# A change to a kernel

A Trainium2 kernel in Tile. Each change is traced through the code before it is run; then its result is given, and at the end why.

## The inputs

The reference program's inputs, by name, type and shape:

~~~text
x: float32 [32, 128, 128]
ctx_1024: float32 [32, 77, 128]
mask_Bx1xSxS2_ff1: float32 [32, 1, 128, 77]
L0_attn_Wq: float32 [128, 128]
L0_attn_Wk: float32 [128, 128]
L0_attn_Wv: float32 [128, 128]
L0_attn_Wo: float32 [128, 128]
L0_attn_gn_weight: float32 [128]
L0_attn_gn_bias: float32 [128]
L0_xattn_wq_w: float32 [128, 128]
L0_xattn_wq_b: float32 [128]
L0_xattn_wk_w: float32 [128, 128]
L0_xattn_wk_b: float32 [128]
L0_xattn_wv_w: float32 [128, 128]
L0_xattn_wv_b: float32 [128]
L0_xattn_wo_w: float32 [128, 128]
L0_xattn_wo_b: float32 [128]
L0_ffn_ln1_g: float32 [128]
L0_ffn_ln1_b: float32 [128]
L0_ffn_attn_w: float32 [128, 128]
L0_ffn_ln2_g: float32 [128]
L0_ffn_ln2_b: float32 [128]
L0_ffn_gate_w: float32 [8, 128]
L0_ffn_gate_proj: float32 [8, 512, 128]
L0_ffn_up_proj: float32 [8, 512, 128]
L0_ffn_down_proj: float32 [8, 128, 512]
L1_attn_W_write: float32 [128, 128]
L1_attn_W_read: float32 [128, 128]
L1_attn_decay: float32 []
L1_attn_log_alpha: float32 []
L1_xattn_Wq: float32 [128, 128]
L1_xattn_Wk: float32 [128, 128]
L1_xattn_Wv: float32 [128, 128]
L1_xattn_Wp: float32 [128, 128]
L1_xattn_bp: float32 [128]
L1_xattn_lq1: float32 [4]
L1_xattn_lk1: float32 [4]
L1_xattn_lq2: float32 [4]
L1_xattn_lk2: float32 [4]
L1_xattn_subln_w: float32 [8]
L1_ffn_Wg: float32 [8, 128]
L1_ffn_W1: float32 [8, 256, 128]
L1_ffn_W2: float32 [8, 128, 256]
L1_ffn_W3: float32 [8, 256, 128]
~~~

## The kernel

This version passes the check below. Parts that the changes do not touch are left out, as marked.

~~~python
import math
from contextlib import ExitStack
import numpy as np
import concourse.bass as bass
import concourse.tile as tile
from concourse import mybir
from concourse._compat import with_exitstack
F32 = mybir.dt.float32
I32 = mybir.dt.int32
U32 = mybir.dt.uint32
AF = mybir.ActivationFunctionType
ALU = mybir.AluOpType
AX = mybir.AxisListType
P = 128
B, S, D = 32, 128, 128
S2 = 78
G = 4
NG = B // G
NE = 8
CAP = B * S // NE
I0, I1 = 512, 256
STEPS = 16
DX = D + NE
KT = 26
HALF = 16
NT = 2 * HALF + NE - 1
WROW = 2 * I0 + (I0 // P) * D
# ... lines 28 to 30 left out
WMATS = [
    "L0_attn_Wq", "L0_attn_Wk", "L0_attn_Wv", "L0_attn_Wo",
    "L0_xattn_wq_w", "L0_xattn_wk_w", "L0_xattn_wo_w", "L0_ffn_attn_w",
    "L1_attn_W_write", "L1_attn_W_read",
    "L1_xattn_Wq", "L1_xattn_Wk", "L1_xattn_Wp",
# ... lines 36 to 42 left out
def shape_constants():
# ... lines 44 to 47 left out
    cols["before"] = (p[:, None] < p[None, :]) * 1.0
    cols["blk16"] = (p[:, None] // 16 == p[None, :] // 16) / 16.0
    cols["lag"] = np.maximum(p[None, :] - 1 - p[:, None], 0)
    cols["parity"] = np.broadcast_to(
# ... lines 52 to 63 left out
    cols["iota8"] = np.broadcast_to(np.arange(NE)[None, :], (P, NE))
    cols["iota32"] = np.broadcast_to(np.arange(32)[None, :], (P, 32))
    cols["before16"] = (p[:, None] // 16 == p[None, :] // 16) & (p[:, None] < p[None, :])
    cols["lower16"] = (p[:, None] // 16 < p[None, :] // 16) / 16.0
    cols["tile_no"] = np.broadcast_to(np.arange(NT)[None, :], (P, NT))
    cols["quad"] = p[:, None] // 32 == np.arange(4)[None, :]
    cols["token"] = p[:, None] + P * (2 * np.arange(16)[None, None, :] + np.arange(2)[None, :, None]).reshape(1, B)
    cols["eps"] = np.full((P, 1), EPS)
    at, parts, n = {}, [], 0
    for name, v in cols.items():
        v = np.asarray(v, np.float32)
        at[name] = (n, n + v.shape[1])
        parts.append(v)
# ... lines 77 to 82 left out
def search_steps():
# ... lines 84 to 87 left out
    return np.ascontiguousarray(np.broadcast_to(steps.reshape(1, -1), (P, 3 * STEPS)).astype(np.int32))
@with_exitstack
def kernel_body(ctx: ExitStack, tc: tile.TileContext, a: dict, at: dict):
    nc = tc.nc
    cp = ctx.enter_context(tc.tile_pool(name="const", bufs=1))
    st = ctx.enter_context(tc.tile_pool(name="stream", bufs=2))
    wk = ctx.enter_context(tc.tile_pool(name="work", bufs=2))
    sm = ctx.enter_context(tc.tile_pool(name="small", bufs=4))
# ... lines 96 to 102 left out
    def bank3(name):
        return bank(name).rearrange("p (b f) -> p b f", b=G)
    cst = cp.tile(list(a["consts"].shape), F32, name="cst")
    nc.sync.dma_start(cst, a["consts"])
    wm = cp.tile([P, len(WMATS), P], F32, name="wm")
    nc.sync.dma_start(wm, a["wmats"])
    vec = cp.tile([P, len(VECS)], F32, name="vec")
# ... lines 110 to 112 left out
    def w_(name):
        return wm[:, WMATS.index(name), :]
# ... lines 115 to 118 left out
    dmat = cp.tile([P, 8, P], F32, name="dmat")
    wv = cp.tile([P, 2, P], F32, name="wv")
    rows = cp.tile([P, 2, P], F32, name="rows")
    lam_in = cp.tile([P, 4, 4], F32, name="lam_in")
    router = cp.tile([P, 2, NE], F32, name="router")
# ... lines 124 to 144 stand in the diff
    nc.sync.dma_start(lam_in, a["lams"])
    nc.sync.dma_start(router, a["router"])
    halves = range(B // HALF)
    table = a["experts0"].rearrange("e p w -> (e p) w")
# ... lines 149 to 155 stand in the diff
        done = []
        for j in range(0, NT, G):
            n = min(G, NT - j)
            done.append(nc.sync.dma_start(xslot[i][j * P : (j + n) * P, :].rearrange("(j p) d -> p j d", p=P), zero[:, :n, :]))
        cleared.append(done)
    pick = [cp.tile([P, 2, NE, HALF], F32, name=f"pick{i}") for i in halves]
    share = [cp.tile([P, HALF, 2], F32, name=f"share{i}") for i in halves]
    place = [cp.tile([P, 2, HALF], I32, name=f"place{i}") for i in halves]
    which = [cp.tile([P, NT], I32, name=f"which{i}") for i in halves]
    score = cp.tile([P, 2, NE, B // 2], F32, name="score")
    xrow = dr.tile([B * S, DX], F32, name="xrow")
    total = dr.tile([B * S, D], F32, name="total")
    slots = dr.tile([NE * CAP], I32, name="slots")
    steps = cp.tile([P, STEPS, 3], I32, name="steps")
    nc.sync.dma_start(steps, a["steps"].rearrange("p (n k) -> p n k", k=3))
    gam = cp.tile([P, 1], F32, name="gam")
    nc.scalar.activation(gam, v_("decay"), AF.Sigmoid)
    lgam = cp.tile([P, 1], F32, name="lgam")
    nc.scalar.activation(lgam, gam, AF.Ln)
    mem = cp.tile([P, P], F32, name="mem")
    nc.scalar.activation(mem, c_("lag"), AF.Exp, scale=lgam)
    nc.vector.tensor_mul(mem, mem, c_("before"))
    alpha = cp.tile([P, 1], F32, name="alpha")
    nc.scalar.activation(alpha, v_("log_alpha"), AF.Exp)
    lprod = cp.tile([P, 2, 4], F32, name="lprod")
    lpair = lam_in.rearrange("p (m t) j -> p m t j", t=2)
    nc.vector.tensor_mul(lprod, lpair[:, :, 0, :], lpair[:, :, 1, :])
    lsum = cp.tile([P, 2], F32, name="lsum")
    nc.vector.tensor_reduce(lsum, lprod, AX.X, ALU.add)
    lexp = cp.tile([P, 2], F32, name="lexp")
    nc.scalar.activation(lexp, lsum, AF.Exp)
    lam = cp.tile([P, 1], F32, name="lam")
    nc.vector.tensor_scalar(lam, lexp[:, 0:1], lexp[:, 1:2], LAMBDA_INIT, ALU.subtract, ALU.add)
    subw = cp.tile([P, 1], F32, name="subw")
    nc.vector.tensor_scalar(subw, v_("subln"), 1.0 - LAMBDA_INIT, None, ALU.mult)
    nlam = cp.tile([P, 1], F32, name="nlam")
    nc.vector.tensor_scalar(nlam, lam, -1.0, None, ALU.mult)
    wp1 = cp.tile([P, P], F32, name="wp1")
    nc.vector.tensor_scalar(wp1, w_("L1_xattn_Wp"), subw, None, ALU.mult)
    pbias = bank("pbias")[:, :P]
    nc.tensor.matmul(pbias, lhsT=v_("L0_xattn_wv_b").broadcast_to([P, P]), rhs=w_("L0_xattn_wo_w"), start=True, stop=True)
    nc.vector.tensor_add(rows[:, 0, :], rows[:, 0, :], pbias)
    def rsqrt(var, n, name):
        r = sm.tile([P, n], F32, tag=f"rs{n}", name=name)
        nc.scalar.activation(r, var, AF.Sqrt, bias=c_("eps"))
        nc.vector.reciprocal(r, r)
        return r
    def layernorm(out, x, name, apply="vector"):
        bs = sm.tile([P, G, 6], F32, tag="bst", name=f"bs_{name}")
        mv = sm.tile([P, G, 2], F32, tag="bmv", name=f"mv_{name}")
        for b in range(G):
            nc.vector.bn_stats(bs[:, b, :], x[:, b, :])
            nc.vector.bn_aggr(mv[:, b, :], bs[:, b, :])
        r = rsqrt(mv[:, :, 1], G, f"r_{name}")
        if apply == "scalar":
            nb = sm.tile([P, G], F32, tag="lnb", name=f"nb_{name}")
            nc.vector.scalar_tensor_tensor(nb, mv[:, :, 0], -1.0, r, ALU.mult, ALU.mult)
            for b in range(G):
                nc.scalar.activation(out[:, b, :], x[:, b, :], AF.Identity, bias=nb[:, b : b + 1], scale=r[:, b : b + 1])
# ... lines 215 to 219 left out
    def transposed(x, name, scale=None, bias=None, out=None, width=D):
        pt = bank3(f"pt_{name}")
        for b in range(G):
            nc.tensor.transpose(pt[:, b, :], x[:, b, :width], ident)
        if out is None:
            out = wk.tile([P, G, S], F32, tag="xT", bufs=3, name=f"xT_{name}")
        if scale is None and bias is None:
            nc.scalar.copy(out, pt)
        else:
            nc.scalar.activation(
                out, pt, AF.Identity, bias=0.0 if bias is None else bias, scale=1.0 if scale is None else scale
            )
        return out
    def per_tile(xT, weight, name):
        po = bank3(f"po_{name}")
        for b in range(G):
            nc.tensor.matmul(po[:, b, :], lhsT=xT[:, b, :], rhs=weight, start=True, stop=True)
        return po
    def new_x(name, tag="xn", bufs=3):
        return st.tile([P, G, D], F32, tag=tag, bufs=bufs, name=name)
# ... lines 240 to 265 stand in the diff
                qT[:, b0 : b0 + 2, :].unsqueeze(2).broadcast_to([P, 2, 2, S]),
                c_("qmask").unsqueeze(1).unsqueeze(3).broadcast_to([P, 2, 2, S]),
                ALU.mult,
            )
            pscs = [pair("rsc") for _ in range(2)]
            for i in range(2):
                for p in range(4):
                    pr = slice(32 * p, 32 * p + 32)
                    nc.tensor.matmul(
                        pscs[p // 2][:, p % 2, i * 256 : i * 256 + 256],
                        lhsT=kT[pr, b0 + i, :],
                        rhs=qm[pr, i, :, :],
# ... lines 278 to 281 left out
            for k in range(2):
                rt = wk.tile([P, 2, 2, 2 * S], F32, tag="pT", bufs=3, name="rt")
                nc.vector.tensor_mul(
                    rt,
                    pscs[k].rearrange("p k (b f) -> p k b f", b=2),
                    dmat[:, 4 * k : 4 * k + 4, :]
                    .rearrange("p (k h) s -> p k (h s)", k=2)
                    .unsqueeze(2)
# ... lines 290 to 311 stand in the diff
            pm[:, : 2 * G], lhsT=c_("blk16"), rhs=mv.rearrange("p b t -> p (b t)"), start=True, stop=True
        )
        gm = sm.tile([P, G, 2], F32, tag="gm", name="gm")
        nc.vector.tensor_copy(gm, pm[:, : 2 * G].rearrange("p (b t) -> p b t", t=2))
        dv = sm.tile([P, G], F32, tag="dv", name="dv")
# ... lines 317 to 321 left out
        nc.vector.tensor_add(var, pd2[:, :G], gm[:, :, 1])
        r = rsqrt(var, G, "gn_r")
        sc = sm.tile([P, G], F32, tag="gsc", name="gsc")
        nc.vector.tensor_scalar(sc, r, v_("L0_attn_gn_weight"), None, ALU.mult)
# ... lines 326 to 338 stand in the diff
        pv = bank("pvc")[:, : 3 * P].rearrange("p (t d) -> p t d", t=3)
        for t in range(3):
            nc.tensor.matmul(
                pv[: 4 * KT, t, :],
                lhsT=c4[:, b].rearrange("p h k -> p (h k)")[:, t::3],
                rhs=wv[:, layer, :],
# ... lines 345 to 351 stand in the diff
    def attend(chunk, vb, num, den):
        for out, lhs in ((num, vb), (den, vmask)):
            for t in range(3):
                for j in range(4):
                    js = slice(32 * j, 32 * j + 32)
                    nc.tensor.matmul(
                        out[js, :],
                        lhsT=lhs[: 4 * KT, t, js],
                        rhs=chunk(j, t),
                        start=(t == 0),
# ... lines 362 to 369 stand in the diff
        qT = wk.tile([P, G, S], F32, tag="qT", name="cqT")
        nc.scalar.activation(
# ... lines 372 to 380 stand in the diff
            nc.gpsimd.tensor_tensor(
                km,
                kT[:, b, :].unsqueeze(1).broadcast_to([P, 4, S2]),
                c_("kmask0").unsqueeze(2).broadcast_to([P, 4, S2]),
                ALU.mult,
            )
            ph = wk.tile([P, 16, S2], F32, tag="prob", bufs=3, name="prob0")
            pscs = [pair("csc") for _ in range(2)]
            for r in range(4):
                rr = slice(32 * r, 32 * r + 32)
                nc.tensor.matmul(
                    pscs[r // 2][:, r % 2, : 4 * S2], lhsT=qT[rr, b, :], rhs=km[rr, :, :], start=True, stop=True
                )
            for k in range(2):
                nc.vector.tensor_mul(
                    ph[:, 8 * k : 8 * k + 8, :].rearrange("p (r h) k -> p r h k", r=2),
                    pscs[k][:, :, : 4 * S2].rearrange("p r (h k) -> p r h k", h=4),
                    mk[:, b, :].unsqueeze(1).unsqueeze(1).broadcast_to([P, 2, 4, S2]),
                )
            z = wk.tile([P, 16, S2], F32, tag="prob", bufs=3, name="z")
            nc.vector.tensor_scalar(z, ph, 0.0, NEG_INF, ALU.is_equal, ALU.mult)
            nc.gpsimd.tensor_tensor(ph, ph, z, ALU.add)
            mx = sm.tile([P, 16], F32, tag="mx", name="mx0")
            nc.vector.tensor_reduce(mx, ph, AX.X, ALU.max)
            nc.gpsimd.tensor_tensor(ph, ph, mx.unsqueeze(2).broadcast_to([P, 16, S2]), ALU.subtract)
            return ph
        def reads(b, ph):
# ... lines 408 to 421 left out
            acc = bank3("pav0")
            attend(lambda j, t: pT[: 4 * KT, j // 2, j % 2, t, :], vbs[b], acc[:, 0, :], acc[:, 1, :])
            rd = wk.tile([P, S], F32, tag="rd", name="rd0")
            nc.vector.reciprocal(rd, acc[:, 1, :])
            nc.vector.tensor_mul(oT[:, b, :], acc[:, 0, :], rd)
        pr = weights(0)
        for b in range(G):
            yield
# ... lines 430 to 436 stand in the diff
        nc.vector.tensor_add(xb, po, xb)
        x2 = new_x(f"x2_{g}", tag="x2", bufs=2)
        layernorm(x2, xb, "l0x")
        return x2
    sent = [[] for _ in halves]
    z2s = {}
    def route(g, x2):
# ... lines 444 to 449 stand in the diff
        nc.vector.tensor_add(h, po, x2)
# ... lines 451 to 456 stand in the diff
        pl = bank("pl")[:, : G * NE].rearrange("p (b e) -> p b e", e=NE)
        for b in range(G):
            nc.tensor.matmul(pl[:, b, :], lhsT=tT[:, b, :], rhs=router[:, 0, :], start=True, stop=True)
        lg = sm.tile([P, G, NE], F32, tag="lg", name="lg")
        nc.vector.tensor_copy(lg, pl)
        tv = sm.tile([P, G, NE], F32, tag="tv", name="tv")
        ti = sm.tile([P, G, NE], U32, tag="ti", name="ti")
        for b in range(G):
            nc.vector.max(tv[:, b, :], lg[:, b, :])
            nc.vector.max_index(ti[:, b, :], tv[:, b, :], lg[:, b, :])
        tf = sm.tile([P, G, 2], F32, tag="tf", name="tf")
        nc.vector.tensor_copy(tf, ti[:, :, 0:2])
        ew = share[half][:, at0 : at0 + G, :]
        nc.vector.tensor_sub(ew, tv[:, :, 0:2], tv[:, :, 0:1].broadcast_to([P, G, 2]))
        nc.scalar.activation(ew, ew, AF.Exp)
        dn = sm.tile([P, G], F32, tag="dn", name="dn")
        nc.vector.tensor_add(dn, ew[:, :, 0], ew[:, :, 1])
        nc.vector.reciprocal(dn, dn)
        nc.vector.tensor_mul(ew, ew, dn.unsqueeze(2).broadcast_to([P, G, 2]))
        for k in range(2):
            nc.vector.tensor_tensor(
                pick[half][:, k, :, at0 : at0 + G],
                c_("iota8").unsqueeze(2).broadcast_to([P, NE, G]),
                tf[:, :, k].unsqueeze(1).broadcast_to([P, NE, G]),
                ALU.is_equal,
            )
    def dispatch(half):
        sel = wk.tile([P, NE, HALF], F32, tag="sel", bufs=1, name="sel")
        nc.vector.tensor_add(sel, pick[half][:, 0], pick[half][:, 1])
# ... lines 486 to 488 left out
        nc.vector.tensor_tensor_scan(rank, ones, pt, 0.0, ALU.mult, ALU.add)
# ... lines 490 to 493 left out
        full = sm.tile([P, 1], I32, tag="full", bufs=1, name="full")
        nc.vector.tensor_scalar(full, po[:, 1:2], 16.0, 127.0, ALU.mult, ALU.add)
# ... lines 496 to 502 left out
        nc.vector.tensor_scalar(off, first_tile, float(P), po[:, 0:1], ALU.mult, ALU.add)
        nc.vector.tensor_scalar(rank, rank, off, -1.0, ALU.add, ALU.add)
# ... lines 505 to 507 left out
        for k in range(2):
            nc.vector.tensor_mul(sel, pick[half][:, k], spot)
            with nc.allow_low_precision(reason="one term is a whole number and the others are zero"):
                nc.vector.tensor_reduce(place[half][:, k, :], sel.rearrange("p e b -> p b e"), AX.X, ALU.add)
# ... lines 512 to 517 left out
        nc.vector.tensor_scalar(which[half], pw, float(P * (NE - 1)), c_("token")[:, 0:1], ALU.min, ALU.add)
        for b in range(HALF):
            for k in range(2):
                put = nc.gpsimd.indirect_dma_start(
                    out=xslot[half],
                    out_offset=bass.IndirectOffsetOnAxis(ap=place[half][:, k, b : b + 1].bitcast(U32), axis=0),
                    in_=z2s[(half * HALF + b) // G][:, b % G, :],
                    in_offset=None,
                )
                after(put, cleared[half])
                for other in sent[half]:
                    tc.declare_no_dep(put.ins, other.ins, reason="no two choices share a slot")
                sent[half].append(put)
            if b % 4 == 3:
                yield
    def sorted_experts(half):
        yield from dispatch(half)
        done = []
        for j0 in range(0, NT, G):
            n = min(G, NT - j0)
            xs = wk.tile([P, G, D], F32, tag="ye", bufs=3, name="xs0")
            get = nc.sync.dma_start(xs[:, :n, :], xslot[half][j0 * P : (j0 + n) * P, :].rearrange("(j p) d -> p j d", p=P))
            after(get, sent[half])
            pt = bank3("pt_xs")
            for j in range(n):
                nc.tensor.transpose(pt[:, j, :], xs[:, j, :], ident)
            xT = wk.tile([P, G, S], F32, tag="tT", bufs=2, name="tT0")
# ... lines 545 to 552 stand in the diff
                    out_offset=None,
                    in_=table,
                    in_offset=bass.IndirectOffsetOnAxis(ap=which[half][:, j0 + j : j0 + j + 1].bitcast(U32), axis=0),
                )
                pg, pu = bank("pg"), bank("pu")
                for i, po in enumerate((pg, pu)):
# ... lines 559 to 561 left out
                            po[:, cs], lhsT=w[:, i * I0 + c * P : i * I0 + (c + 1) * P], rhs=xT[:, j, :], start=True, stop=True
                        )
                sg = wk.tile([P, I0], F32, tag="t2", bufs=4, name="sg")
                nc.scalar.activation(sg, pg, AF.Silu)
# ... lines 566 to 585 stand in the diff
            for k in range(2):
                nc.gpsimd.indirect_dma_start(
                    out=both[:, k, :],
                    out_offset=None,
                    in_=yslot[half],
                    in_offset=bass.IndirectOffsetOnAxis(ap=place[half][:, k, at0 + b : at0 + b + 1].bitcast(U32), axis=0),
                )
            for k in range(2):
# ... lines 594 to 600 stand in the diff
        xT = wk.tile([P, G, S + 1], F32, tag="xTm", bufs=1, name="xTm")
        nc.gpsimd.memset(xT[:, :, 0:1], 0.0)
        transposed(x3, "mem", out=xT[:, :, 1:])
        pv = per_tile(xT[:, :, 1:], w_("L1_attn_W_write"), "mv")
        v = wk.tile([P, G, D], F32, tag="t2", bufs=4, name="mval")
        nc.scalar.copy(v, pv)
        pm = bank3("pm")
        for b in range(G):
# ... lines 609 to 614 stand in the diff
        rT = wk.tile([P, G, S], F32, tag="xT", bufs=3, name="rT")
        nc.scalar.copy(rT, pr)
        po = per_tile(rT, w_("L1_attn_W_read"), "mr")
# ... lines 618 to 634 stand in the diff
        kms = [wk.tile([P, 2, 8, S2], F32, tag="prob", bufs=3, name="km1") for _ in range(2)]
        km = [kms[b // 2][:, b % 2] for b in range(G)]
        for b in range(G):
            nc.gpsimd.tensor_tensor(
                km[b],
                kT[:, b, :].unsqueeze(1).broadcast_to([P, 8, S2]),
                c_("kmask1").unsqueeze(2).broadcast_to([P, 8, S2]),
                ALU.mult,
            )
        vbs = [values(c4, b, 1) for b in range(G)]
        mx = wk.tile([P, 4, G, 2, 4], F32, tag="mx1", name="mx1")
        for b in range(G):
            for k in range(2):
                pscs = [pair("dsc") for _ in range(2)]
                for w in range(4):
                    rr = slice(32 * w, 32 * w + 32)
                    nc.tensor.matmul(
                        pscs[w // 2][:, w % 2, : 4 * S2],
                        lhsT=qT[rr, b, :],
# ... lines 654 to 657 left out
                for m in range(2):
                    nc.vector.tensor_reduce(
                        mx[:, 2 * m : 2 * m + 2, b, k, :],
                        pscs[m][:, :, : 4 * S2].rearrange("p r (h k) -> p r h k", h=4),
# ... lines 662 to 664 left out
            yield
# ... lines 666 to 669 left out
        def weights(b):
            pTs = [wk.tile([P, 2, 2, 3, S], F32, tag="pT", bufs=3, name="pT1") for _ in range(2)]
            for k in range(2):
                pts = [pair("dst") for _ in range(2)]
                fold = c_("fold")[:, (2 * b + k) * 4 * KT : (2 * b + k + 1) * 4 * KT]
                for t in range(3):
                    for w in range(4):
                        rr = slice(32 * w, 32 * w + 32)
                        nc.tensor.matmul(
                            pts[w // 2][: 4 * KT, w % 2, t * S : (t + 1) * S],
                            lhsT=km[b][rr, 4 * k : 4 * k + 4, :].rearrange("p h k -> p (h k)")[:, t::3],
                            rhs=qT[rr, b, :],
# ... lines 682 to 701 left out
        def reads(b, pTs):
            acc = bank("pav1").rearrange("p (m n s) -> p m n s", m=2, n=2)
            for m in range(2):
                attend(
                    lambda j, t: pTs[m][: 4 * KT, j % 2, j // 2, t, :], vbs[b], acc[:, m, 0, :], acc[:, m, 1, :]
                )
            rd = wk.tile([P, 2, S], F32, tag="rd2", name="rd1")
            nc.vector.reciprocal(rd, acc[:, :, 1, :])
            nc.vector.tensor_mul(rd, acc[:, :, 0, :], rd)
            nc.vector.scalar_tensor_tensor(oT[:, b, :], rd[:, 1, :], nlam, rd[:, 0, :], ALU.mult, ALU.add)
# ... lines 712 to 717 stand in the diff
        nc.tensor.matmul(ps2, lhsT=c_("blk8"), rhs=sq.rearrange("p b s -> p (b s)"), start=True, stop=True)
        rms = wk.tile([P, G * S], F32, tag="t2", bufs=4, name="rms")
# ... lines 720 to 732 stand in the diff
            nc.tensor.matmul(pl[:, b, :], lhsT=x5T[:, b, :], rhs=router[:, 1, :], start=True, stop=True)
        nc.vector.tensor_copy(both[:, :, D:], pl)
        nc.vector.tensor_copy(
            score[:, :, :, g * G // 2 : (g + 1) * G // 2].rearrange("p j e i -> p i j e"),
# ... lines 737 to 739 left out
        nc.sync.dma_start(xrow[rows_g, :].rearrange("(b s) d -> s b d", s=S), both)
        nc.sync.dma_start(total[rows_g, :].rearrange("(b s) d -> s b d", s=S), x5)
    tk = None
    def small(shape, dtype, name, bufs=1):
        return tk.tile(shape, dtype, tag=name, bufs=bufs, name=name)
# ... lines 745 to 748 left out
    def choose():
        pt = bank3("pt_score")
        for j in range(2):
            nc.tensor.transpose(pt[:, j, :], score[:, j, :, :].rearrange("p e i -> p (e i)"), ident)
        sT = wk.tile([P, 2 * P], F32, tag="qT", name="sT")
        nc.vector.tensor_copy(sT, pt[:, 0:2, :].rearrange("p j s -> p (j s)"))
        enough = CAP / 16 - 1 / 32
        def count(out, op, scalar, total):
            nc.vector.tensor_scalar(out, sT, scalar, None, op, ALU.add, accum_out=total)
        hit = wk.tile([P, 2 * P], F32, tag="t2", bufs=4, name="hit")
        c0 = small([P, 1], F32, "c0")
        count(hit, ALU.is_ge, 0.0, c0)
        tot = summed(c_("blk16"), c0, 1, "sign")
        key = small([P, 1], I32, "key")
        nc.vector.tensor_scalar(key, tot, enough, -1.0, ALU.is_lt, ALU.mult)
        cand = small([P, 3], I32, "cand", 2)
        nc.vector.tensor_tensor(cand, steps[:, 0, :], key.broadcast_to([P, 3]), ALU.bitwise_xor)
        for n in range(STEPS):
            sh, k = max(29 - 2 * n, 0), 3 if n < STEPS - 1 else 1
            cnt = small([P, 3], F32, "cnt", 2)
# ... lines 769 to 771 left out
            gain = small([P, 3], F32, "gain", 2)
            nc.vector.tensor_scalar(gain[:, :k], tot, enough, float(1 << sh), ALU.is_ge, ALU.mult)
            up = small([P, 1], I32, "up", 2)
            with nc.allow_low_precision(reason="sums of a few powers of two"):
                nc.vector.tensor_reduce(up, gain[:, :k], AX.X, ALU.add)
            if n < STEPS - 1:
                cand = small([P, 3], I32, "cand", 2)
                nc.vector.scalar_tensor_tensor(
                    cand, steps[:, n + 1, :], up, key.broadcast_to([P, 3]), ALU.bitwise_xor, ALU.bitwise_xor
# ... lines 781 to 783 left out
        above = wk.tile([P, 2 * P], F32, tag="qT", name="above")
        same = wk.tile([P, 2 * P], F32, tag="qm", bufs=1, name="same")
        cc = small([P, 2], F32, "cc")
        count(above, ALU.is_gt, least, cc[:, 0:1])
        count(same, ALU.is_equal, least, cc[:, 1:2])
        need = small([P, 1], F32, "need")
        nc.vector.tensor_scalar(need, summed(c_("blk16"), cc[:, 0:1], 1, "above"), -16.0, float(CAP), ALU.mult, ALU.add)
        off = small([P, 2], F32, "off")
        nc.vector.tensor_copy(off, summed(c_("before16"), cc, 2, "off"))
        ra = wk.tile([P, 2 * P], F32, tag="t2", bufs=4, name="ra")
        rs = wk.tile([P, 2 * P], F32, tag="t2", bufs=4, name="rs")
        one = wk.tile([P, 2 * P], F32, tag="t2", bufs=4, name="one")
# ... lines 796 to 802 stand in the diff
        nc.vector.tensor_scalar(rs, rs, off[:, 1:2], need, ALU.add, ALU.min)
        nc.vector.scalar_tensor_tensor(ra, ra, off[:, 0:1], rs, ALU.add, ALU.add)
        nc.vector.tensor_mul(ra, ra, keep)
        pp = bank3("pt_place")
# ... lines 807 to 809 left out
    def strength(taken):
        flat = score.rearrange("p j e i -> p e j i")
        part = small([P, NE], F32, "part", 2)
# ... lines 813 to 815 left out
        t8 = small([NE, 1], F32, "t8")
        nc.vector.tensor_reduce(t8, pT[:NE, :P], AX.X, ALU.max)
        dg = small([NE, NE], F32, "dg")
        nc.vector.tensor_scalar(dg, ident[:NE, :NE], t8, -1.0, ALU.mult, ALU.mult)
        pb = bank("pb2")[:, :NE]
# ... lines 821 to 827 stand in the diff
        nc.scalar.activation(w, w, AF.Exp)
        nc.gpsimd.tensor_tensor(w, w, taken, ALU.mult)
        part = small([P, NE], F32, "part", 2)
        nc.vector.tensor_reduce(part, w.rearrange("p j e i -> p e j i"), AX.XY, ALU.add)
        inv = small([P, NE], F32, "inv")
        nc.vector.reciprocal(inv, summed(ones, part, NE, "sum"))
# ... lines 834 to 846 stand in the diff
        for q in range(2):
            es = slice(4 * q, 4 * q + 4)
            po = bank("pslot")[:, :64]
            for j in range(2):
                ol = wk.tile([P, H, 4, 16], F32, tag="pT", bufs=3, name="ol")
                nc.vector.tensor_tensor(
                    ol.rearrange("p i e x -> p e i x"),
                    lo[:, j, es, :].unsqueeze(3).broadcast_to([P, 4, H, 16]),
                    c_("iota32")[:, :16].unsqueeze(1).unsqueeze(1).broadcast_to([P, 4, H, 16]),
# ... lines 856 to 858 left out
                nc.gpsimd.tensor_tensor(flat, flat, token[:, j, :].unsqueeze(2).broadcast_to([P, H, 64]), ALU.mult)
                for k in range(2):
                    ks = slice(k * H // 2, (k + 1) * H // 2)
                    oh = wk.tile([P, H // 2, 4, 32], F32, tag="prob", bufs=3, name="oh")
                    nc.vector.tensor_tensor(
                        oh.rearrange("p i e x -> p e i x"),
                        hi[:, j, es, ks].unsqueeze(3).broadcast_to([P, 4, H // 2, 32]),
                        c_("iota32").unsqueeze(1).unsqueeze(1).broadcast_to([P, 4, H // 2, 32]),
                        ALU.is_equal,
                    )
                    for i in range(H // 2):
                        nc.tensor.matmul(
                            po,
                            lhsT=oh[:, i].rearrange("p e x -> p (e x)"),
                            rhs=ol[:, k * H // 2 + i].rearrange("p e x -> p (e x)"),
                            start=(j == 0 and k == 0 and i == 0),
                            stop=(j == 1 and k == 1 and i == H // 2 - 1),
                        )
            own = small([P, 4, 16], F32, "own", 2)
            nc.vector.tensor_tensor(
                own, po.rearrange("p (e x) -> p e x", e=4), c_("quad").unsqueeze(2).broadcast_to([P, 4, 16]), ALU.mult
            )
            ids = small([P, 16], I32, "ids", 2)
            with nc.allow_low_precision(reason="one term is a whole number and the others are zero"):
                nc.vector.tensor_reduce(ids, own.rearrange("p e x -> p x e"), AX.X, ALU.add)
            part = slots[4 * q * CAP : 4 * (q + 1) * CAP]
            nc.sync.dma_start(part.rearrange("(p x) -> p x", x=16), ids)
            ix = small([P, 4, 4], I32, "ix", 2)
            nc.sync.dma_start(ix, part.rearrange("(e p t) -> p e t", e=4, t=4))
            index.append(ix)
        return index, taken
    def moe1(index, taken):
        nh = I1 // P
        wts = []
        for e in range(0, NE, 2):
            w = wk.tile([P, 2, 2 * I1 + nh * D], F32, tag="wt", bufs=3, name="wt1")
# ... lines 895 to 897 left out
        for e in range(0, NE, 2):
            xs = wk.tile([P, 2, 4, DX], F32, tag="pT", bufs=3, name="xs")
# ... lines 900 to 910 left out
        ntop, inv = strength(taken)
        before = []
        for e in range(NE):
            xs = rows_of[e]
            tT = wk.tile([P, G, S], F32, tag="xT", bufs=3, name="tT1")
            transposed(xs, "x5b", out=tT, width=D)
            gate = small([P, 4], F32, "gate", 2)
            nc.scalar.activation(gate, xs[:, :, D + e], AF.Exp, bias=ntop[:, e : e + 1])
            nc.vector.tensor_scalar(gate, gate, inv[:, e : e + 1], None, ALU.mult)
            hts = []
            for c in range(I1 // P):
# ... lines 922 to 928 left out
                hts.append(sg)
            pd = bank3("pd1")
            for t in range(4):
                for c in range(I1 // P):
                    nc.tensor.matmul(
                        pd[:, t, :], lhsT=hts[c][:, t * S : (t + 1) * S], rhs=wts[e][:, 2 * I1 + c * D : 2 * I1 + (c + 1) * D],
                        start=(c == 0), stop=(c == I1 // P - 1),
                    )
            ye = wk.tile([P, G, D], F32, tag="ye", bufs=3, name="ye")
            nc.vector.tensor_tensor(ye, pd, gate.unsqueeze(2).broadcast_to([P, 4, D]), ALU.mult)
            now = []
            for t in range(4):
                add = nc.gpsimd.indirect_dma_start(
                    out=total,
                    out_offset=bass.IndirectOffsetOnAxis(ap=index[e // 4][:, e % 4, t : t + 1].bitcast(U32), axis=0),
                    in_=ye[:, t, :],
                    in_offset=None,
                    compute_op=ALU.add,
                )
                after(add, before)
                for other in now:
                    tc.declare_no_dep(add.ins, other.ins, reason="rows of one expert differ")
                now.append(add)
            before = now
        for g in range(NG):
            yg = pre("ysum")
            get = nc.sync.dma_start(yg, total[g * G * S : (g + 1) * G * S, :].rearrange("(b s) d -> s b d", s=S))
            after(get, before)
            y = new_x(f"out_{g}")
            layernorm(y, yg, "l1f", apply="scalar")
            nc.sync.dma_start(x_out[g], y)
    def after(inst, others):
        for other in others:
# ... lines 962 to 1005 stand in the diff
def laid_out(i):
    natural = {"L0_xattn_wq_w", "L0_xattn_wk_w", "L0_xattn_wo_w"}
    packed, at, dmat = shape_constants()
    x = i["x"].reshape(B * S, D)
    last_again = np.minimum(np.arange(S2), S2 - 2)
    d = {"x": x, "mask": i["mask_Bx1xSxS2_ff1"].reshape(B, S, S2 - 1)[:, :, last_again]}
    d["ctxT"] = np.transpose(i["ctx_1024"][:, last_again], (2, 0, 1))
    d["wmats"] = np.stack([i[n] if n in natural else i[n].T for n in WMATS], axis=1)
    named = dict(i, subln=np.tile(i["L1_xattn_subln_w"], 16))
    named["decay"] = np.broadcast_to(i["L1_attn_decay"].reshape(1), (P,))
    named["log_alpha"] = np.broadcast_to(i["L1_attn_log_alpha"].reshape(1), (P,))
    d["vecs"] = np.stack([named[n] for n in VECS], axis=1)
    d["rows"] = np.broadcast_to(np.stack([i["L0_xattn_wo_b"], i["L1_xattn_bp"]])[None], (P, 2, P))
    d["lams"] = np.broadcast_to(np.stack([i[n] for n in LAMS])[None], (P, 4, 4))
    d["wv"] = np.stack([i["L0_xattn_wv_w"], i["L1_xattn_Wv"].T], axis=1)
    d["router"] = np.stack([i["L0_ffn_gate_w"].T, i["L1_ffn_Wg"].T], axis=1)
    for layer, (gate, up, down) in enumerate(
        (("L0_ffn_gate_proj", "L0_ffn_up_proj", "L0_ffn_down_proj"), ("L1_ffn_W1", "L1_ffn_W3", "L1_ffn_W2"))
    ):
        w = i[down]
        w = np.transpose(w.reshape(NE, D, w.shape[2] // P, P), (0, 3, 2, 1)).reshape(NE, P, -1)
        d[f"experts{layer}"] = np.concatenate([np.transpose(i[gate], (0, 2, 1)), np.transpose(i[up], (0, 2, 1)), w], axis=2)
    d["consts"], d["dmat"], d["steps"] = packed, dmat, search_steps()
    return {k: np.ascontiguousarray(v) for k, v in d.items()}, at
def kernel(**inputs):
    import concourse.bacc as bacc
    from concourse.bass_utils import run_bass_kernel_spmd
    data, at = laid_out({k: np.asarray(v) for k, v in inputs.items()})
# ... lines 1034 to 1038 left out
    aps["out"] = nc.dram_tensor("out_0", (B * S, D), F32, kind="ExternalOutput").ap()
# ... lines 1040 to 1042 left out
    return r.results[0]["out_0"].reshape(B, S, D)
~~~

## The check

Each version is built for the chip and then run in the instruction-level simulator with its race detector on. The run must end, and the outputs must be finite and agree with the reference within bounds. A version can fail by a data race, a semaphore race, a deadlock, NaN or inf, wrong values, a read of memory that it has not written, or a refusal by the build. The simulator fills memory that was never written with NaN and refuses most reads of bytes that still belong to an earlier tile. Tile gives a tile its slot at its first write; tiles of one tag take their slots in the order in which the code first writes them, while other ready work may be reordered; a deadlock over slots is found when the kernel is built.

## Change 1, to the kernel above

~~~diff
--- before.py
+++ after.py
@@ -124,21 +124,20 @@
     x_in = a["x"].rearrange("(g b s) d -> g s b d", b=G, s=S)
     x_out = a["out"].rearrange("(g b s) d -> g s b d", b=G, s=S)
     loaded = {}
-    def context_rows(g):
+    def load_x(g):
+        xg = st.tile([P, G, D], F32, tag="xg", name=f"xg{g}")
+        nc.sync.dma_start(xg, x_in[g])
+        loaded[g] = xg
+    def load_context(g):
         c4 = st.tile([P, G, 4, S2], F32, tag="c4", bufs=1, name=f"c4{g}")
         for h in range(4):
             nc.sync.dma_start(c4[:, :, h, :], a["ctxT"][:, g * G : (g + 1) * G, :])
         return c4
-    def load(g):
-        xg = st.tile([P, G, D], F32, tag="xg", name=f"xg{g}")
-        nc.sync.dma_start(xg, x_in[g])
-        cT = st.tile([P, G, S2], F32, tag="cT", bufs=3, name=f"cT{g}")
-        nc.sync.dma_start(cT, a["ctxT"][:, g * G : (g + 1) * G, :])
-        c4 = context_rows(g)
+    def load_mask(g):
         mk = st.tile([P, G, S2], F32, tag="mk", name=f"mk{g}")
         nc.sync.dma_start(mk, a["mask"][g * G : (g + 1) * G].rearrange("b s k -> s b k"))
-        loaded[g] = (xg, cT, mk, c4)
-    load(0)
+        return mk
+    load_x(0)
     nc.sync.dma_start(dmat, a["dmat"].rearrange("p (h t) -> p h t", h=8))
     nc.sync.dma_start(wv, a["wv"])
     nc.sync.dma_start(rows, a["rows"])
@@ -149,7 +148,7 @@
     xslot = [dr.tile([NT * P, D], F32, name=f"xslot{i}") for i in halves]
     yslot = [dr.tile([NT * P, D], F32, name=f"yslot{i}") for i in halves]
     accrow = dr.tile([NG, P, G, D], F32, name="accrow")
-    zero = cp.tile([P, G, D], F32, name="zero")
+    zero = st.tile([P, G, D], F32, tag="z2", bufs=HALF // G, name="zero")
     nc.gpsimd.memset(zero, 0.0)
     cleared = []
     for i in halves:
@@ -240,26 +239,27 @@
     def pre(name):
         return st.tile([P, G, D], F32, tag="pre", bufs=2, name=name)
     def retention(g):
-        xg = loaded[g][0]
+        xg = loaded[g]
+        if g + 1 < NG:
+            load_x(g + 1)
         xT3 = transposed(xg, "x")
         xT = xT3.rearrange("p b s -> p (b s)")
         pq = bank("pq")
         nc.tensor.matmul(pq, lhsT=w_("L0_attn_Wq"), rhs=xT, start=True, stop=True)
-        qT = wk.tile([P, G, S], F32, tag="qT", name="rqT")
+        qT = wk.tile([P, G, S], F32, tag="rq", name="rqT")
         nc.scalar.copy(qT, pq.rearrange("p (b s) -> p b s", b=G))
         pk = bank("pk")
         nc.tensor.matmul(pk, lhsT=w_("L0_attn_Wk"), rhs=xT, start=True, stop=True)
-        kT = wk.tile([P, G, S], F32, tag="qT", name="rkT")
+        kT = wk.tile([P, G, S], F32, tag="rq", name="rkT")
         nc.scalar.copy(kT, pk.rearrange("p (b s) -> p b s", b=G))
         pv = per_tile(xT3, w_("L0_attn_Wv"), "rv")
         par = c_("parity").rearrange("p (t f) -> p t f", t=2)
-        py = bank3("py")
+        vz = wk.tile([P, 2, G, D], F32, tag="vz", bufs=1, name="vz")
+        for t in range(2):
+            nc.vector.tensor_mul(vz[:, t], pv, par[:, t, :].unsqueeze(1).broadcast_to([P, G, D]))
+        yield
+        yr = wk.tile([P, G, S], F32, tag="yr", bufs=1, name="yr")
         for b0 in range(0, G, 2):
-            vz = wk.tile([P, 2, 2, D], F32, tag="vz", bufs=1, name="vz")
-            for t in range(2):
-                nc.vector.tensor_mul(
-                    vz[:, :, t, :], pv[:, b0 : b0 + 2, :], par[:, t, :].unsqueeze(1).broadcast_to([P, 2, D])
-                )
             qm = wk.tile([P, 2, 2, S], F32, tag="qm", bufs=1, name="qm")
             nc.gpsimd.tensor_tensor(
                 qm,
@@ -290,22 +290,25 @@
                     .broadcast_to([P, 2, 2, 2 * S]),
                 )
                 rts.append(rt)
+            py = bank3("py")
             for i in range(2):
                 for t in range(2):
                     for p in range(4):
                         pr = slice(32 * p, 32 * p + 32)
                         nc.tensor.matmul(
-                            py[pr, b0 + i, :],
-                            lhsT=vz[:, i, t, pr],
+                            py[pr, i, :],
+                            lhsT=vz[:, t, b0 + i, pr],
                             rhs=rts[p // 2][:, p % 2, i, t * S : (t + 1) * S],
                             start=(t == 0),
                             stop=(t == 1),
                             skip_group_check=True,
                         )
+            nc.scalar.copy(yr[:, b0 : b0 + 2, :], py[:, :2, :])
+            yield
         bs = sm.tile([P, G, 6], F32, tag="bst", name="gn_bs")
         mv = sm.tile([P, G, 2], F32, tag="bmv", name="gn_mv")
         for b in range(G):
-            nc.vector.bn_stats(bs[:, b, :], py[:, b, :])
+            nc.vector.bn_stats(bs[:, b, :], yr[:, b, :])
             nc.vector.bn_aggr(mv[:, b, :], bs[:, b, :])
         pm = bank("gn_pm")
         nc.tensor.matmul(
@@ -326,13 +329,14 @@
         bi = sm.tile([P, G], F32, tag="gbi", name="gbi")
         nc.vector.tensor_mul(bi, gm[:, :, 0], sc)
         nc.vector.tensor_scalar(bi, bi, -1.0, v_("L0_attn_gn_bias"), ALU.mult, ALU.add)
+        yield
         yn = wk.tile([P, G, S], F32, tag="xT", bufs=3, name="yn")
         for b in range(G):
-            nc.scalar.activation(yn[:, b, :], py[:, b, :], AF.Identity, bias=bi[:, b : b + 1], scale=sc[:, b : b + 1])
+            nc.scalar.activation(yn[:, b, :], yr[:, b, :], AF.Identity, bias=bi[:, b : b + 1], scale=sc[:, b : b + 1])
         po = per_tile(yn, w_("L0_attn_Wo"), "ro")
         y = pre("ry")
         nc.vector.tensor_add(y, po, xg)
-        x1 = new_x(f"x1_{g}")
+        x1 = new_x(f"x1_{g}", tag="x1", bufs=2)
         layernorm(x1, y, "l0a")
         return x1
     def values(c4, b, layer):
@@ -345,7 +349,7 @@
                 start=True,
                 stop=True,
             )
-        vb = st.tile([P, 3, P], F32, tag="vb", bufs=2 * G, name="vb")
+        vb = st.tile([P, 3, P], F32, tag="vb", bufs=6, name="vb")
         nc.vector.tensor_mul(vb[: 4 * KT], pv[: 4 * KT], vmask[: 4 * KT])
         return vb
     vmask = c_("vmask").rearrange("p (t d) -> p t d", t=3)
@@ -362,8 +366,7 @@
                         stop=(t == 2),
                         skip_group_check=True,
                     )
-    def cross0(g, x1, vbs):
-        cT, mk = loaded[g][1:3]
+    def cross0(g, x1, c4, mk):
         xT = transposed(x1, "c0")
         pq = bank("cpq")
         nc.tensor.matmul(pq, lhsT=w_("L0_xattn_wq_w"), rhs=xT.rearrange("p b s -> p (b s)"), start=True, stop=True)
@@ -372,9 +375,10 @@
             qT, pq.rearrange("p (b s) -> p b s", b=G), AF.Identity, bias=v_("L0_xattn_wq_b")
         )
         pk = bank("cpk")[:, : G * S2]
-        nc.tensor.matmul(pk, lhsT=w_("L0_xattn_wk_w"), rhs=cT.rearrange("p b k -> p (b k)"), start=True, stop=True)
+        nc.tensor.matmul(pk, lhsT=w_("L0_xattn_wk_w"), rhs=c4[:, :, 0, :], start=True, stop=True)
         kT = wk.tile([P, G, S2], F32, tag="ckT", name="ckT")
         nc.scalar.activation(kT, pk.rearrange("p (b k) -> p b k", b=G), AF.Identity, bias=v_("L0_xattn_wk_b"))
+        vbs = [values(c4, b, 0) for b in range(G)]
         oT = wk.tile([P, G, S], F32, tag="oT", name="oT0")
         def weights(b):
             km = wk.tile([P, 4, S2], F32, tag="km", name="km0")
@@ -430,7 +434,8 @@
             ahead = weights(b + 1) if b + 1 < G else None
             reads(b, pr)
             pr = ahead
-        yield
+        return oT
+    def joined0(g, x1, oT):
         po = per_tile(oT, w_("L0_xattn_wo_w"), "c0")
         xb = pre("c0xb")
         nc.gpsimd.tensor_tensor(xb, x1, rows[:, 0, :].unsqueeze(1).broadcast_to([P, G, D]), ALU.add)
@@ -444,6 +449,7 @@
         half, at0 = divmod(g * G, HALF)
         z = new_x("z1")
         layernorm(z, x2, "ln1")
+        yield
         zT = transposed(z, "ln1", scale=v_("L0_ffn_ln1_g"), bias=v_("L0_ffn_ln1_b"))
         po = per_tile(zT, w_("L0_ffn_attn_w"), "fa")
         h = pre("fh")
@@ -451,6 +457,7 @@
         z2 = st.tile([P, G, D], F32, tag="z2", bufs=HALF // G, name=f"z2_{g}")
         layernorm(z2, h, "ln2")
         z2s[g] = z2
+        yield
         tT = transposed(z2, "ln2", scale=v_("L0_ffn_ln2_g"), bias=v_("L0_ffn_ln2_b"))
         nc.gpsimd.tensor_tensor(h, x2, h, ALU.add)
         nc.sync.dma_start(accrow[g], h)
@@ -545,8 +552,10 @@
             nc.scalar.activation(
                 xT[:, :n, :], pt[:, :n, :], AF.Identity, bias=v_("L0_ffn_ln2_b"), scale=v_("L0_ffn_ln2_g")
             )
-            pd = bank3("pd")
+            y = wk.tile([P, G, D], F32, tag="y0", bufs=2, name="y0")
             for j in range(n):
+                if j % 2 == 0:
+                    pd = bank3("pd")
                 w = wk.tile([P, WROW], F32, tag="wt", bufs=3, name="wt")
                 nc.gpsimd.indirect_dma_start(
                     out=w,
@@ -566,20 +575,19 @@
                 nc.vector.tensor_mul(sg, sg, pu)
                 for c in range(I0 // P):
                     nc.tensor.matmul(
-                        pd[:, j, :],
+                        pd[:, j % 2, :],
                         lhsT=sg[:, c * P : (c + 1) * P],
                         rhs=w[:, 2 * I0 + c * D : 2 * I0 + (c + 1) * D],
                         start=(c == 0),
                         stop=(c == I0 // P - 1),
                     )
-                if j % 2:
+                if j % 2 or j == n - 1:
+                    nc.scalar.copy(y[:, j - j % 2 : j + 1, :], pd[:, : j % 2 + 1, :])
                     yield
-            y = wk.tile([P, G, D], F32, tag="ye", bufs=3, name="y0")
-            nc.scalar.copy(y[:, :n, :], pd[:, :n, :])
             nc.sync.dma_start(yslot[half][j0 * P : (j0 + n) * P, :].rearrange("(j p) d -> p j d", p=P), y[:, :n, :])
     def combined(g):
         half, at0 = divmod(g * G, HALF)
-        acc = st.tile([P, G, D], F32, tag="facc", bufs=2, name="facc")
+        acc = st.tile([P, G, D], F32, tag="facc", bufs=1, name="facc")
         nc.sync.dma_start(acc, accrow[g])
         for b in range(G):
             both = wk.tile([P, 2, D], F32, tag="two", bufs=4, name="two")
@@ -594,7 +602,9 @@
                 nc.vector.scalar_tensor_tensor(
                     acc[:, b, :], both[:, k, :], share[half][:, at0 + b, k : k + 1], acc[:, b, :], ALU.mult, ALU.add
                 )
-        x3 = new_x(f"x3_{g}", tag="x3", bufs=2)
+            if b == 1:
+                yield
+        x3 = new_x(f"x3_{g}", tag="x3", bufs=1)
         layernorm(x3, acc, "l0f")
         return x3
     def memory(g, x3):
@@ -609,6 +619,7 @@
             nc.tensor.matmul(pm[:, b, :], lhsT=xT[:, b, 0:S], rhs=xT[:, b, 1:], start=True, stop=True)
         am = wk.tile([P, G, S], F32, tag="t2", bufs=4, name="am")
         nc.vector.tensor_mul(am, pm, mem.unsqueeze(1).broadcast_to([P, G, S]))
+        yield
         pr = bank3("pr")
         for b in range(G):
             nc.tensor.matmul(pr[:, b, :], lhsT=v[:, b, :], rhs=am[:, b, :], start=True, stop=True)
@@ -618,17 +629,17 @@
         y = pre("my")
         nc.gpsimd.tensor_tensor(y, x3, x3, ALU.add)
         nc.vector.scalar_tensor_tensor(y, po, alpha, y, ALU.mult, ALU.add)
-        x4 = new_x(f"x4_{g}")
+        x4 = new_x(f"x4_{g}", tag="x4", bufs=2)
         layernorm(x4, y, "l1a")
         return x4
-    def cross1(g, x4, cT, c4):
+    def cross1(g, x4, c4):
         xT = transposed(x4, "c1")
         pq = bank("dpq")
         nc.tensor.matmul(pq, lhsT=w_("L1_xattn_Wq"), rhs=xT.rearrange("p b s -> p (b s)"), start=True, stop=True)
         qT = wk.tile([P, G, S], F32, tag="qT", name="dqT")
         nc.scalar.copy(qT, pq.rearrange("p (b s) -> p b s", b=G))
         pk = bank("dpk")[:, : G * S2]
-        nc.tensor.matmul(pk, lhsT=w_("L1_xattn_Wk"), rhs=cT.rearrange("p b k -> p (b k)"), start=True, stop=True)
+        nc.tensor.matmul(pk, lhsT=w_("L1_xattn_Wk"), rhs=c4[:, :, 0, :], start=True, stop=True)
         kT = wk.tile([P, G, S2], F32, tag="ckT", name="dkT")
         nc.scalar.copy(kT, pk.rearrange("p (b k) -> p b k", b=G))
         oT = wk.tile([P, G, S], F32, tag="oT", name="oT1")
@@ -712,6 +723,8 @@
         for b in range(G):
             reads(b, weights(b))
             yield
+        return oT
+    def joined1(g, x4, oT):
         sq = wk.tile([P, G, S], F32, tag="t2", bufs=4, name="sq")
         nc.scalar.activation(sq, oT, AF.Square)
         ps2 = bank("prms")
@@ -720,13 +733,15 @@
         nc.scalar.activation(rms, ps2, AF.Sqrt, bias=c_("eps"))
         nc.vector.reciprocal(rms, rms)
         nc.vector.tensor_mul(oT, oT, rms.rearrange("p (b s) -> p b s", b=G))
+        yield
         po = per_tile(oT, wp1, "c1")
         xb = pre("c1xb")
         nc.gpsimd.tensor_tensor(xb, x4, rows[:, 1, :].unsqueeze(1).broadcast_to([P, G, D]), ALU.add)
         nc.vector.tensor_add(xb, po, xb)
-        both = st.tile([P, G, DX], F32, tag="x5", bufs=2, name="x5")
+        both = st.tile([P, G, DX], F32, tag="x5", bufs=1, name="x5")
         x5 = both[:, :, :D]
         layernorm(x5, xb, "l1x")
+        yield
         x5T = transposed(x5, "x5")
         pl = bank("pl1")[:, : G * NE].rearrange("p (b e) -> p b e", e=NE)
         for b in range(G):
@@ -796,7 +811,7 @@
         nc.gpsimd.memset(one, 1.0)
         nc.vector.tensor_tensor_scan(ra, one, above, 0.0, ALU.mult, ALU.add)
         nc.vector.tensor_tensor_scan(rs, one, same, 0.0, ALU.mult, ALU.add)
-        keep = small([P, 2 * P], F32, "keep")
+        keep = wk.tile([P, 2 * P], F32, tag="oT", name="keep")
         nc.vector.tensor_scalar(keep, rs, off[:, 1:2], need, ALU.add, ALU.is_le)
         nc.vector.tensor_mul(keep, keep, same)
         nc.vector.tensor_add(keep, keep, above)
@@ -821,7 +836,7 @@
         nc.tensor.matmul(pb, lhsT=ones[:NE, :], rhs=dg, start=True, stop=True)
         ntop = small([P, NE], F32, "ntop")
         nc.vector.tensor_copy(ntop, pb)
-        w = small([P, 2, NE, B // 2], F32, "wt")
+        w = wk.tile([P, 2, NE, B // 2], F32, tag="oT", name="wtop")
         wide = ntop.unsqueeze(2).broadcast_to([P, NE, B // 2])
         for j in range(2):
             nc.gpsimd.tensor_tensor(w[:, j], score[:, j], wide, ALU.add)
@@ -834,13 +849,13 @@
         return ntop, inv
     def gathered(place):
         H = B // 2
-        pi = small([P, 2, NE, H], I32, "pi")
+        pi = st.tile([P, 2, NE, H], I32, tag="z2", bufs=HALF // G, name="pi")
         nc.vector.tensor_scalar(pi, place, -1.0, None, ALU.add)
-        taken = small([P, 2, NE, H], F32, "taken")
+        taken = st.tile([P, 2, NE, H], F32, tag="z2", bufs=HALF // G, name="taken")
         nc.vector.tensor_scalar(taken, place, 0.5, None, ALU.is_ge)
-        hi = small([P, 2, NE, H], I32, "hi")
+        hi = st.tile([P, 2, NE, H], I32, tag="z2", bufs=HALF // G, name="hi")
         nc.vector.tensor_scalar(hi, pi, 4, None, ALU.arith_shift_right)
-        lo = small([P, 2, NE, H], I32, "lo")
+        lo = st.tile([P, 2, NE, H], I32, tag="z2", bufs=HALF // G, name="lo")
         nc.vector.tensor_scalar(lo, pi, 15, None, ALU.bitwise_and)
         token = c_("token").rearrange("p (j i) -> p j i", j=2)
         index = []
@@ -962,44 +977,59 @@
             tc.add_manual_dep(
                 inst.ins, other.ins.name, mybir.DependencyInfo(mybir.DependencyClass.Sync, mybir.DependencyReason.DATA)
             )
-    def load_context(g):
-        cT = st.tile([P, G, S2], F32, tag="cT", bufs=3, name=f"cTb{g}")
-        nc.sync.dma_start(cT, a["ctxT"][:, g * G : (g + 1) * G, :])
-        return cT, context_rows(g)
-    def first(g):
-        if g + 1 < NG:
-            load(g + 1)
-        x1 = retention(g)
+    held = {}
+    def before0(g):
+        held["in", g] = load_context(g), load_mask(g)
+        held["x1", g] = yield from retention(g)
+    def cross_0(g):
+        held["oT", g] = yield from cross0(g, held["x1", g], *held.pop(("in", g)))
+    def after0(g):
+        x2 = joined0(g, held.pop(("x1", g)), held.pop(("oT", g)))
         yield
-        x2 = yield from cross0(g, x1, [values(loaded[g][3], b, 0) for b in range(G)])
+        yield from route(g, x2)
+    def before1(g):
+        x3 = yield from combined(g)
         yield
-        route(g, x2)
-    context = {}
-    def last(g):
-        x3 = combined(g)
-        yield
-        x4 = memory(g, x3)
-        yield
-        cT, c4 = context.pop(g)
-        if g + 1 < NG:
-            context[g + 1] = load_context(g + 1)
-        yield from cross1(g, x4, cT, c4)
-    def chain(stage, groups):
-        for g in groups:
-            yield from stage(g)
+        held["in", g] = load_context(g)
+        held["x4", g] = yield from memory(g, x3)
+    def cross_1(g):
+        held["oT", g] = yield from cross1(g, held["x4", g], held.pop(("in", g)))
+    def after1(g):
+        yield from joined1(g, held.pop(("x4", g)), held.pop(("oT", g)))
+    def chain(*stages):
+        for stage in stages:
+            yield from stage
             yield
     def weave(*streams):
         streams = list(streams)
         while streams:
             for s in list(streams):
-                if next(s, streams) is streams:
-                    streams.remove(s)
-    low, high = range(NG // 2), range(NG // 2, NG)
-    weave(chain(first, low))
-    weave(chain(first, high), sorted_experts(0))
-    context[0] = load_context(0)
-    weave(chain(last, low), sorted_experts(1))
-    weave(chain(last, high))
+                for _ in range(s[1]):
+                    if next(s[0], streams) is streams:
+                        streams.remove(s)
+                        break
+    def some(stream, n):
+        for _ in range(n):
+            if next(stream, stream) is stream:
+                return
+            yield
+    slots_of = [(0, g) for g in range(NG)] + [(1, g) for g in range(NG)]
+    crossing, before, behind = (cross_0, cross_1), (before0, before1), (after0, after1)
+    sorting = [sorted_experts(i) for i in halves]
+    runs = {4: 0, 5: 0, 6: 0, 9: 1, 10: 1}
+    weave((before[0](0), 1))
+    for n, (layer, g) in enumerate(slots_of):
+        side = []
+        if n:
+            side.append(behind[slots_of[n - 1][0]](slots_of[n - 1][1]))
+        if n + 1 < len(slots_of):
+            side.append(before[slots_of[n + 1][0]](slots_of[n + 1][1]))
+        streams = [(crossing[layer](g), 1), (chain(*side), 2)]
+        if n in runs:
+            last_run = n + 1 not in runs
+            streams.append((some(sorting[runs[n]], 1000 if last_run else (8 if layer == 0 else 12)), 2))
+        weave(*streams)
+    weave((after1(NG - 1), 1))
     tk = ctx.enter_context(tc.tile_pool(name="topk", bufs=1))
     index, taken = gathered(choose())
     moe1(index, taken)
~~~

### Trace

1. The diff, hunk by hunk.
- Loads: `load` splits into `load_x` (tag xg), `load_context` (c4, bufs=1) and `load_mask` (mk). Tag cT goes.
- `zero` moves to stream tag z2, four slots.
- `retention`: becomes a generator. qT/kT go to tag rq, `vz` covers all four b, and `py` is taken per b0 pair and copied to `yr`.
- Group norm reads `yr`. x1 gets its own tag.
- vb goes from 8 slots to 6.
- `cross0` takes `c4, mk`, uses `c4[:, :, 0, :]` as K source and returns oT. `joined0` is the tail.
- `route` gains two yields.
- Expert loop: `pd` per pair of tiles, y on tag y0.
- `combined`: facc and x3 at bufs=1, one yield. `memory`: one yield, x4 tag.
- `cross1`/`joined1` split, x5 at bufs=1.
- Top-k: keep and wtop on oT; pi, taken, hi, lo on z2.
- Driver: `slots_of`, `runs`, `some`, and a weave with step weights.

2. Loads. `load_context` writes all four h rows of c4 from the same `ctxT` slice, so `c4[:, :, 0, :]` has the values cT had. The operand is [P, G, S2] with strides 4·78 and 1, against a flat 312-column output. The element counts agree, and 312 fp32 columns are 1248 bytes, inside one 2 KiB bank. This closes.

3. c4 with one slot. `before0(g+1)` runs beside `cross_0(g)`, and its c4 load needs group g's c4 released. The last readers of c4(g) are the `cpk` matmul and `values(c4, b, 0)`, all before the first yield of `cross0`. The crossing stream is listed first, so its first step emits them before the side stream loads c4(g+1). vb has six slots for four per group; the next group's third vb waits on `reads` of an earlier group, already emitted. This closes.

4. `retention`. `vz[:, t]` is [P, G, D], and `lhsT=vz[:, t, b0 + i, pr]` picks the same value that `vz[:, i, t, pr]` held. `py[pr, i, :]` for i = 0, 1 is copied by `nc.scalar.copy(yr[:, b0 : b0 + 2, :], py[:, :2, :])`. Trips b0=0 and b0=2 fill yr 0..3 before `bn_stats`. ScalarE may read PSUM. This closes.

5. Expert `pd`. For n=4, j=0 takes a bank, j=1 copies y[0:2], j=2 takes another and j=3 copies y[2:4]. NT=39, so the last j0=36 has n=3: at j=2 `j == n - 1` copies y[2:3] from `pd[:, :1]`. The store takes `y[:, :n]`. This closes.

6. Tag z2. First writes run zero, z2_0, z2_1, z2_2, z2_3 (after zero's clearing DMAs), then z2_4, which needs z2_0's scatters. Those belong to `dispatch(0)`, so when `dispatch(0)` is emitted matters. The driver must be run by hand.

7. Driver, early slots. `slots_of[n]` is (0, n) for n=0..7. At slot n the side chain holds `after0(n-1)`, then `before` of slot n+1. At n=1 it routes group 0, at n=2 group 1, at n=3 group 2. Hence `pick[0][:, :, :, 0:12]` is written by the end of slot 3. Group 3 (at0 = 12) is routed by `after0(3)` in the side chain of slot 4.

8. Slot 4. `runs` has `4: 0`, so `sorting[0]` joins this same weave, third after the crossing and the chain, with weight 2. Is group 3's `pick` written before `dispatch(0)` reads it? Round 1:
- crossing: one step of `cross_0(4)`.
- chain, first step: `joined0` has no yield, so it runs to `yield` in `after0`.
- chain, second step: `route(3)` does `layernorm(z, x2, "ln1")` and stops at the new `yield`. No router matmul, no `pick` write.
- sorting, first step: `yield from dispatch(half)` begins with `nc.vector.tensor_add(sel, pick[half][:, 0], pick[half][:, 1])`, over all HALF=16 columns.

Columns 12 to 15 have no writer yet.

9. Could anything else have filled those columns? `pick` is created by `cp.tile([P, 2, NE, HALF], ...)` in the const pool, and no memset follows in the printed lines there. Its printed writer is `pick[half][:, k, :, at0 : at0 + G]` in `route`. For g=3 that comes in the chain's fourth step, since the third ends at the yield after `z2s[g] = z2`. The fourth step is in round 2, after sorting's first two steps.

10. Could the scheduler move the write ahead? Dependencies follow traced order: `route(3)`'s `is_equal` write is traced after the `tensor_add` read, so it is a write after a read and must wait for it. The read therefore meets unwritten bytes on every schedule. The simulator has those bytes as NaN, and they are in no earlier tile.

11. What follows. `sel` feeds `rank` through `tensor_tensor_scan`, and from there `place[0]`, the row offsets of the scatter. Group 3's `share` is not read until `combined`. `z2s[3]` exists in time if the left-out lines hold no yield: sorting's first round covers b=0..7, and round 2's chain step sets it before b=12. So there is no Python error; the `pick` read is the earlier event.

12. Half 1. Group 7 is routed at n=8 by `after0(7)`, and `runs` starts half 1 at n=9, one slot later, so `pick[1]` is complete. That is the order half 0 lacks.

13. `combined(0)` belongs to `before1(0)` in slot 7. The last run of half 0 is slot 6, with a quota of 1000 steps, so `yslot[0]` is all emitted. `combined(4)` stands in slot 11, after slot 10's last run. This closes.

14. Top-k reuse. pi, taken, hi and lo are [P, 2, 8, 16], 1024 bytes, in 2048-byte z2 slots, four live at once. z2_4..7 are released by `dispatch(1)`, emitted in slot 9. keep and wtop, 1 KiB each, fit oT slots. This closes.

15. Weighing. The slot tags and bank splits hold where followed. The fault is certain on every schedule: `dispatch(0)` starts in slot 4, two steps into `after0(3)`, and adds `pick[0]` columns 12..15 before any instruction writes them. The likely outcome is a stop on a read of never-written memory. The same bytes showing up as NaN further on is the alternative label.

Verdict before the run: it reads memory that it has not written, or goes out of bounds (chance of passing: 4 in 100).

### Result

The version read memory that it had not written, or went out of bounds.

~~~text
RuntimeError: Attempt to read data for sbuf tensor pick0_120 (id: 16) accessed memory that's partially uninitialized
~~~

## Trying a fix

Step 8 found it: `pick0_120` is `pick[0]`, whose columns 12 to 15 `route(3)` writes only in round 2 of slot 4, after `dispatch(0)` has added them. A repair must start `sorting[0]` after slot 4 yet finish in slot 6, since slot 7 traces `combined(0)`; removing key 4 does both.

~~~diff
--- before.py
+++ after.py
@@ -1017,5 +1017,5 @@
     crossing, before, behind = (cross_0, cross_1), (before0, before1), (after0, after1)
     sorting = [sorted_experts(i) for i in halves]
-    runs = {4: 0, 5: 0, 6: 0, 9: 1, 10: 1}
+    runs = {5: 0, 6: 0, 9: 1, 10: 1}
     weave((before[0](0), 1))
     for n, (layer, g) in enumerate(slots_of):
~~~

Slot 4's weave drains `after0(3)`, so `dispatch(0)` reads a complete `pick[0]` in slot 5. `z2_4` comes in round 2, after the scatters of `z2_0` and `z2_1` in round 1. Slot 5 takes 8 of about 20 + 4 steps and slot 6's quota of 1000 takes the rest before `combined(0)`. The risk is a slot deadlock on a shared tag such as `t2`, or another fault that the early stop hid; the order otherwise closes. Chance of passing: 80 in 100.

The patched version passed the check.

The pass confirms that starting half 0 in slot 5 is enough and shows no slot deadlock; the patched version was not run on a chip. It cures the fault, giving up slot 4's overlap of `sorting[0]` with `cross_0(4)`. "must start `sorting[0]` after slot 4 yet finish in slot 6" is too strong: a wait inside slot 4 for the end of `route(3)` would also do, and four sorting steps could still precede `combined(0)` in slot 7 if half 0 ran there too.

## Why change 1 failed

The rule comes from the check and the message: a `tensor_add` read of SBUF bytes that nothing has written is refused. A whole-tile read has to be traced after the last write that fills a slice of the tile.

In the original, `weave(chain(first, low))` finished before `sorted_experts(0)` was started, and `route` had no yield of its own.

A chip, not run, would be harmed: the code emits the read before the write, so stale values enter `rank` and the scatter offsets.

The trace in hindsight. Step 8 decided it, by running round 1 of slot 4 by hand; steps 9 and 10 closed off another writer and a reordering. Step 12 holds too: half 1 starts one slot after group 7's routing, and the patched version gives half 0 the same order.

The recounts hold: 39 tiles give a last n of 3, dispatch covers b=0..7 in two steps, and `z2_4` needs `z2_0`'s scatters, which the patched version still emits a round earlier. Step 11 leaned on left-out lines of `dispatch`, and step 9 spoke for printed lines only. The result settles step 15's doubt between a refused read and a later NaN. The pass, with the start of half 0 as the one thing moved, bears out that no writer was missing.

To carry over. When generator streams are rewoven or new yields are added inside a producer, step by hand the rounds up to the consumer's start and check that every slice of a shared tile is written before the consumer's first whole-tile read is emitted.
